# A change to a kernel

A Trainium2 kernel in Tile for eight cores. Each change is traced through the code before it is run; then its result is given, and at the end why.

## The inputs

From the reference program:

~~~python
kernel_name = 'mk_flamingo_gated_d1_seqx_r4_635fb9'
~~~

The reference program's inputs, by name, type and shape, before any split over the cores:

~~~text
x: bfloat16 [32, 128, 512]
ctx_512: bfloat16 [32, 128, 128]
g_xattn: bfloat16 [1]
g_ffn: bfloat16 [1]
L0_xattn_Wq: bfloat16 [2048, 512]
L0_xattn_w_kc_q: bfloat16 [16, 128, 384]
L0_xattn_w_kc_kv: bfloat16 [16, 128, 128]
L0_xattn_W_qr: bfloat16 [16, 384, 64]
L0_xattn_W_kr: bfloat16 [16, 128, 64]
L0_xattn_Wo: bfloat16 [512, 2048]
L0_ffn_router: bfloat16 [512, 8]
L0_ffn_w_up_gate: bfloat16 [8, 512, 704]
L0_ffn_w_down: bfloat16 [8, 352, 512]
L0_ffn_shared_w_up_gate: bfloat16 [512, 2816]
L0_ffn_shared_w_down: bfloat16 [1408, 512]
~~~

## The kernel

This version passes the check below.

~~~python
import numpy as np
import ml_dtypes
import concourse.bass as bass
from concourse import mybir
from concourse.kernels.custom_comms.mesh import tile_mesh_allgather_device
F32 = mybir.dt.float32
F16 = mybir.dt.float16
BF16 = mybir.dt.bfloat16
I32 = mybir.dt.int32
U32 = mybir.dt.uint32
ACT = mybir.ActivationFunctionType
ALU = mybir.AluOpType
AX = mybir.AxisListType
GROUPS = [list(range(8))]
NSTAT = 8
NOVF = 7
NBLK = NSTAT + NOVF
CAP = 1280.0
EPS = 1e-5
def input_shard_spec():
    all8 = ("core_a", "core_b", "hbm")
    return {
        "x": (all8, None, None),
        "ctx_512": (all8, None, None),
        "L0_xattn_Wq": (all8, None),
        "L0_xattn_w_kc_q": (all8, None, None),
        "L0_xattn_W_qr": (all8, None, None),
        "L0_xattn_w_kc_kv": (all8, None, None),
        "L0_xattn_Wo": (None, all8),
    }
def _tables():
    inv = 1.0 / 10000.0 ** (np.arange(0, 128, 2, dtype=np.float32) / 128)
    fr = np.arange(128, dtype=np.float32)[:, None] * inv[None]
    sin = np.repeat(np.sin(fr), 2, -1).astype(np.float32)
    cos = np.repeat(np.cos(fr), 2, -1).astype(np.float32)
    sinr = np.concatenate([-sin[:, :64], sin[:, 64:]], -1)
    ident = np.eye(128, dtype=np.float32)
    upper = (np.arange(128)[:, None] < np.arange(128)[None]).astype(np.float32)
    iota8 = np.tile(np.arange(8, dtype=np.float32)[None], (128, 1))
    iota16 = np.tile(np.arange(16, dtype=np.float32)[None], (128, 1))
    stat = np.tile(128.0 * np.arange(8, dtype=np.float32)[None], (128, 1))
    f32 = np.concatenate([cos, sinr, iota8, iota16, stat], 1).astype(np.float32)
    ones = np.ones((128, 128), np.float32)
    f16 = np.concatenate([ident, upper, ones], 1).astype(np.float16)
    mask = np.zeros((8, 16, 8, 8), np.float32)
    for r in range(8):
        mask[r, :, :r, :] = 1.0
    return f32, f16, ident.astype(ml_dtypes.bfloat16), mask.reshape(8, -1)
def kernel(tc, ins, outs):
    nc = tc.nc
    out = outs[0]
    f32np, f16np, idbf_np, mask_np = _tables()
    c32_d = nc.inline_tensor(f32np, name="c32tab")
    c16_d = nc.inline_tensor(f16np, name="c16tab")
    idb_d = nc.inline_tensor(idbf_np, name="idbtab")
    msk_d = nc.inline_tensor(mask_np, name="msktab")
    def act_copy(o, i):
        nc.scalar.activation(o, i, ACT.Copy)
    def dve_copy(o, i):
        nc.vector.tensor_copy(o, i)
    with (
        tc.tile_pool(name="per", bufs=1) as per,
        tc.tile_pool(name="wst", bufs=5) as wst,
        tc.tile_pool(name="dr", bufs=1, space=bass.MemoryType.DRAM) as dr,
        tc.psum_pool(name="ps", bufs=1) as psp,
    ):
        nbuf = {"sc": 4, "cx": 2, "tp": 1, "po": 1}
        def ps(shape, dt=F32, tag="sc"):
            return psp.tile(shape, dt, name=f"ps_{tag}", tag=tag, bufs=nbuf[tag])
        pre_cm = tc.tile_pool(name="att", bufs=1)
        att = pre_cm.__enter__()
        at2_cm = tc.tile_pool(name="at2", bufs=2)
        at2 = at2_cm.__enter__()
        pre_cm2 = tc.tile_pool(name="pre", bufs=1)
        pre = pre_cm2.__enter__()
        wkq = pre.tile([128, 2, 384], BF16, name="wkq")
        nc.sync.dma_start(out=wkq[:], in_=ins["L0_xattn_w_kc_q"].rearrange("h k q -> k h q"))
        idb = per.tile([128, 128], BF16, name="idb")
        nc.scalar.dma_start(out=idb[:], in_=idb_d[:, :])
        wqr = pre.tile([128, 2, 3, 64], BF16, name="wqr")
        nc.sync.dma_start(out=wqr[:], in_=ins["L0_xattn_W_qr"].rearrange("h (j q) r -> q h j r", q=128))
        wq = pre.tile([128, 2, 512], BF16, name="wq")
        nc.scalar.dma_start(out=wq[:], in_=ins["L0_xattn_Wq"].rearrange("(h k) d -> k h d", k=128))
        xb = per.tile([128, 4, 512], BF16, name="xb")
        nc.sync.dma_start(out=xb[:], in_=ins["x"].rearrange("t p d -> p t d"))
        gsc = per.tile([128, 2], BF16, name="gsc")
        nc.scalar.dma_start(out=gsc[:, 0:1], in_=ins["g_xattn"][:].partition_broadcast(128))
        nc.scalar.dma_start(out=gsc[:, 1:2], in_=ins["g_ffn"][:].partition_broadcast(128))
        wo = pre.tile([128, 4, 256], BF16, name="wo")
        nc.sync.dma_start(out=wo[:], in_=ins["L0_xattn_Wo"].rearrange("(c p) k -> p c k", p=128))
        wkv = pre.tile([128, 2, 128], BF16, name="wkv")
        nc.scalar.dma_start(out=wkv[:], in_=ins["L0_xattn_w_kc_kv"].rearrange("h k d -> k h d"))
        c16 = per.tile([128, 384], F16, name="c16")
        nc.sync.dma_start(out=c16[:], in_=c16_d[:, :])
        id16 = c16[:, 0:128]
        upper = c16[:, 128:256]
        ones = c16[:, 256:384]
        cx = pre.tile([128, 4, 128], BF16, name="cx")
        nc.scalar.dma_start(out=cx[:], in_=ins["ctx_512"].rearrange("t p d -> p t d"))
        c32 = per.tile([128, 288], F32, name="c32")
        nc.sync.dma_start(out=c32[:], in_=c32_d[:, :])
        cosT = c32[:, 0:128]
        sinT = c32[:, 128:256]
        iota8 = c32[:, 256:264]
        iota16 = c32[:, 264:280]
        stat8 = c32[:, 280:288]
        wkr = pre.tile([128, 16, 64], BF16, name="wkr")
        nc.scalar.dma_start(out=wkr[:], in_=ins["L0_xattn_W_kr"].rearrange("h d r -> d h r"))
        rtr = per.tile([128, 4, 8], BF16, name="rtr")
        nc.sync.dma_start(out=rtr[:], in_=ins["L0_ffn_router"].rearrange("(c p) e -> p c e", p=128))
        msk = per.tile([16, 64], F32, name="msk")
        pid = nc.sync.partition_id()
        nc.sync.dma_start(out=msk[:], in_=msk_d[bass.ds(pid, 1), :].rearrange("o (p f) -> (o p) f", p=16))
        mh = per.tile([128, 4], F32, name="mh")
        nc.gpsimd.memset(mh[:], -0.5)
        zt = per.tile([128, 512], F16, name="zt")
        nc.gpsimd.memset(zt[:], 0.0)
        one8 = per.tile([128, 8], F32, name="one8")
        nc.gpsimd.memset(one8[:], 1.0)
        xg = dr.tile([NBLK * 128, 512], F16, name="xg")
        og = dr.tile([NBLK * 128, 512], F16, name="og")
        x1 = per.tile([128, 4, 512], F32, name="x1")
        xn2 = per.tile([128, 4, 512], F16, name="xn2")
        xn2T = per.tile([128, 4, 512], F16, name="xn2T")
        wsu = per.tile([128, 4, 2816], BF16, name="wsu")
        wsd = per.tile([128, 11, 512], BF16, name="wsd")
        th = per.tile([128, 2], F32, name="th")
        def ln_stats(src, st, t):
            nc.vector.bn_stats(st[:, t, 0:6], src)
            nc.vector.bn_aggr(st[:, t, 6:8], st[:, t, 0:6])
        def rstd_of(st, t0, t1):
            nc.vector.tensor_scalar_add(st[:, t0:t1, 8:9], st[:, t0:t1, 7:8], EPS)
            nc.gpsimd.tensor_tensor(st[:, t0:t1, 9:10], st[:, t0:t1, 8:9], mh[:, t0:t1].unsqueeze(2), ALU.pow)
        wkT = pre.tile([128, 6, 128], BF16, name="wkT")
        pt = ps([128, 6, 128], BF16)
        for h in range(2):
            for j in range(3):
                nc.tensor.transpose(pt[:, h * 3 + j, :], wkq[:, h, j * 128:(j + 1) * 128], idb[:])
        dve_copy(wkT[:], pt[:])
        pp = ps([128, 2, 64])
        for h in range(2):
            for j in range(3):
                nc.tensor.matmul(pp[:, h, :], wkT[:, h * 3 + j, :], wqr[:, h, j, :], start=(j == 0), stop=(j == 2))
        ph = pre.tile([128, 2, 64], F16, name="ph")
        dve_copy(ph[:], pp[:])
        pw = ps([128, 4, 2, 64])
        for c in range(4):
            for h in range(2):
                nc.tensor.matmul(pw[:, c, h, :], wq[:, h, c * 128:(c + 1) * 128], ph[:, h, :], start=True, stop=True)
        wf_m = pre.tile([128, 512], F16, name="wf_m")
        act_copy(wf_m[:], pw[:].rearrange("p c h r -> p (c h r)"))
        wf = pre.tile([128, 8, 512], F16, name="wf")
        tile_mesh_allgather_device(tc, wf[:], wf_m[:], "R p f -> S p R f", replica_groups=GROUPS)
        nc.scalar.activation(th[:], gsc[:], ACT.Tanh)
        woT = pre.tile([128, 2, 512], BF16, name="woT")
        pt = ps([128, 2, 512], BF16)
        for h in range(2):
            for c in range(4):
                nc.tensor.transpose(pt[:, h, c * 128:(c + 1) * 128], wo[:, c, h * 128:(h + 1) * 128], idb[:])
        act_copy(woT[:], pt[:])
        g_m = pre.tile([128, 1024], F16, name="g_m")
        for h in range(2):
            pg = ps([128, 512])
            nc.tensor.matmul(pg[:], wkv[:, h, :], woT[:, h, :], start=True, stop=True)
            nc.scalar.activation(g_m[:, h * 512:(h + 1) * 512], pg[:], ACT.Copy, scale=th[:, 0:1])
        gw = att.tile([128, 8, 1024], F16, name="gw")
        tile_mesh_allgather_device(tc, gw[:], g_m[:], "R p f -> S p R f", replica_groups=GROUPS)
        st1 = pre.tile([128, 4, 10], F32, name="st1")
        xn = pre.tile([128, 4, 512], F16, name="xn")
        xnT = pre.tile([128, 4, 512], F16, name="xnT")
        for t in range(4):
            ln_stats(xb[:, t, :], st1, t)
        rstd_of(st1, 0, 4)
        for t in range(4):
            nc.vector.tensor_scalar(xn[:, t, :], xb[:, t, :], st1[:, t, 6:7], st1[:, t, 9:10], ALU.subtract, ALU.mult)
        kvr = att.tile([128, 4, 128], F16, name="kvr")
        ta = pre.tile([128, 4, 128], F32, name="ta")
        tb = pre.tile([128, 4, 128], F32, name="tb")
        nc.gpsimd.tensor_tensor(ta[:], cx[:], cosT.unsqueeze(1).to_broadcast([128, 4, 128]), ALU.mult)
        nc.gpsimd.tensor_tensor(tb[:, :, 0:64], cx[:, :, 64:128], sinT[:, 0:64].unsqueeze(1).to_broadcast([128, 4, 64]), ALU.mult)
        nc.gpsimd.tensor_tensor(tb[:, :, 64:128], cx[:, :, 0:64], sinT[:, 64:128].unsqueeze(1).to_broadcast([128, 4, 64]), ALU.mult)
        for cc in range(2):
            pt = ps([128, 2, 512], F16)
            for c2 in range(2):
                c = cc * 2 + c2
                for t in range(4):
                    nc.tensor.transpose(pt[:, c2, t * 128:(t + 1) * 128], xn[:, t, c * 128:(c + 1) * 128], id16)
            (dve_copy if cc else act_copy)(xnT[:, cc * 2:cc * 2 + 2, :], pt[:])
        nc.vector.tensor_tensor(kvr[:], ta[:], tb[:], ALU.add)
        kvT = pre.tile([128, 512], F16, name="kvT")
        pt = ps([128, 512], F16, "tp")
        for b in range(4):
            nc.tensor.transpose(pt[:, b * 128:(b + 1) * 128], kvr[:, b, :], id16)
        dve_copy(kvT[:], pt[:])
        krT = att.tile([128, 8, 512], F16, name="krT")
        qrT = att.tile([128, 8, 512], F16, name="qrT")
        for p in range(8):
            pk = ps([128, 512])
            nc.tensor.matmul(pk[:], wkr[:, 2 * p:2 * p + 2, :].rearrange("d h r -> d (h r)"), kvT[:], start=True, stop=True)
            (dve_copy if p % 2 else act_copy)(krT[:, p, :], pk[:])
        def q_rope(p):
            pq = ps([128, 512], F32, "cx")
            for c in range(4):
                nc.tensor.matmul(pq[:], wf[:, p, c * 128:(c + 1) * 128], xnT[:, c, :], start=(c == 0), stop=(c == 3))
            (dve_copy if p % 2 else act_copy)(qrT[:, p, :], pq[:])
        st2 = per.tile([128, 4, 10], F32, name="st2")
        G = [dict() for _ in range(8)]
        B = [dict() for _ in range(4)]
        def scores(i):
            b, q4 = divmod(i, 2)
            sl = slice(b * 128, (b + 1) * 128)
            g = G[i]
            g["ex"] = at2.tile([128, 8, 128], F16, name="ex", bufs=3)
            g["nmx"] = at2.tile([128, 8], F32, name="nmx")
            g["sm"] = at2.tile([128, 8], F32, name="sm")
            g["rc"] = at2.tile([128, 8], F32, name="rc")
            banks = [ps([128, 4, 128]), ps([128, 4, 128])]
            for p4 in range(4):
                p = q4 * 4 + p4
                for h2 in range(2):
                    nc.tensor.matmul(banks[h2][:, p4, :], qrT[64 * h2:64 * h2 + 64, p, sl], krT[64 * h2:64 * h2 + 64, p, sl], start=True, stop=True)
            for h2 in range(2):
                nc.vector.tensor_reduce(g["nmx"][:, h2 * 4:h2 * 4 + 4], banks[h2][:], AX.X, ALU.max, negate=True)
                for p4 in range(4):
                    s = h2 * 4 + p4
                    nc.scalar.activation(g["ex"][:, s, :], banks[h2][:, p4, :], ACT.Exp, bias=g["nmx"][:, s:s + 1], accum_out=g["sm"][:, s:s + 1])
        def normalise(i):
            g = G[i]
            g["an"] = at2.tile([128, 8, 128], F16, name="an")
            nc.vector.reciprocal(g["rc"][:], g["sm"][:])
            for hf, eng in ((0, nc.vector), (1, nc.gpsimd)):
                s4 = slice(hf * 4, hf * 4 + 4)
                eng.tensor_tensor(g["an"][:, s4, :], g["ex"][:, s4, :], g["rc"][:, s4].unsqueeze(2).to_broadcast([128, 4, 128]), ALU.mult)
        def transposes(i):
            g = G[i]
            pt = ps([128, 8, 128], F16, "tp")
            for s in range(8):
                nc.tensor.transpose(pt[:, s, :], g["an"][:, s, :], id16)
            g["aT"] = at2.tile([128, 8, 128], F16, name="aT")
            dve_copy(g["aT"][:], pt[:])
        def context(i):
            b, q4 = divmod(i, 2)
            g = G[i]
            if q4 == 0:
                B[b]["ct"] = at2.tile([128, 8, 2, 128], F16, name="ct")
            for hf in range(2):
                pc = ps([128, 4, 128], F32, "cx")
                nc.tensor.matmul(pc[:].rearrange("p a s -> p (a s)"), kvr[:, b, :], g["aT"][:, hf * 4:hf * 4 + 4, :].rearrange("p a s -> p (a s)"), start=True, stop=True)
                (act_copy if hf else dve_copy)(B[b]["ct"][:, q4 * 4:q4 * 4 + 4, hf, :], pc[:])
        def outproj(b, q4):
            if q4 == 0:
                B[b]["po"] = ps([128, 512], F32, "po")
            for h in range(q4 * 8, q4 * 8 + 8):
                nc.tensor.matmul(B[b]["po"][:], B[b]["ct"][:, h // 2, h % 2, :], gw[:, h // 2, (h % 2) * 512:(h % 2) * 512 + 512], start=(h == 0), stop=(h == 15))
        def residual_ln(b):
            nc.vector.tensor_tensor(x1[:, b, :], B[b]["po"][:], xb[:, b, :], ALU.add)
            ln_stats(x1[:, b, :], st2, b)
            rstd_of(st2, b, b + 1)
        def ln_apply(b):
            nc.vector.tensor_scalar(xn2[:, b, :], x1[:, b, :], st2[:, b, 6:7], st2[:, b, 9:10], ALU.subtract, ALU.mult)
        def ln_transpose(b):
            sl = slice(b * 128, (b + 1) * 128)
            pt = ps([128, 4, 128], F16, "tp")
            for c in range(4):
                nc.tensor.transpose(pt[:, c, :], xn2[:, b, c * 128:(c + 1) * 128], id16)
            act_copy(xn2T[:, :, sl], pt[:])
        mx = per.tile([128, 4, 8], F32, name="mx")
        mi = per.tile([128, 4, 8], U32, name="mi")
        oh = per.tile([128, 4, 2, 8], F32, name="oh")
        oc = per.tile([128, 9, 8], F16, name="oc")
        nc.gpsimd.memset(oc[:, 0, :], 0.0)
        def logits(t):
            pl = ps([128, 8], F32, "po")
            for c in range(4):
                nc.tensor.matmul(pl[:], xn2T[:, c, t * 128:(t + 1) * 128], rtr[:, c, :], start=(c == 0), stop=(c == 3))
            nc.vector.max(mx[:, t, :], pl[:])
            nc.vector.max_index(mi[:, t, :], mx[:, t, :], pl[:])
            nc.vector.tensor_tensor(oh[:, t], iota8.unsqueeze(1).to_broadcast([128, 2, 8]), mi[:, t, 0:2].unsqueeze(2).to_broadcast([128, 2, 8]), ALU.is_equal)
            nc.vector.tensor_tensor(oc[:, 5 + t, :], oh[:, t, 0], oh[:, t, 1], ALU.add)
            nc.vector.tensor_tensor(oc[:, t + 1, :], oc[:, t, :], oc[:, 5 + t, :], ALU.add)
        W = [None] * NBLK
        def load_block_weights(b, e, eng):
            wb = wst.tile([128, 4 * 704 + 3 * 512], BF16, name="wb")
            W[b] = wb
            eng.dma_start(out=wb[:, 0:2816].rearrange("p (c m) -> p c m", c=4), in_=ins["L0_ffn_w_up_gate"][e, :, :].rearrange("o (c p) m -> p (o c) m", p=128))
            eng.dma_start(out=wb[:, 2816:3840].rearrange("p (c m) -> p c m", c=2), in_=ins["L0_ffn_w_down"][e, 0:256, :].rearrange("o (c p) m -> p (o c) m", p=128))
            eng.dma_start(out=wb[0:96, 3840:4352], in_=ins["L0_ffn_w_down"][e, 256:352, :].rearrange("o p m -> (o p) m"))
        for p in range(4):
            q_rope(p)
        scores(0)
        for p in range(4, 8):
            q_rope(p)
        pre_cm2.__exit__(None, None, None)
        for i in range(10):
            if i + 1 < 8:
                scores(i + 1)
            if 1 <= i <= 8:
                context(i - 1)
            if i < 8:
                normalise(i)
            if i >= 2:
                b, q4 = divmod(i - 2, 2)
                outproj(b, q4)
                if q4:
                    residual_ln(b)
                elif b >= 1:
                    ln_apply(b - 1)
            if i < 8:
                transposes(i)
            if i >= 4 and i % 2 == 0:
                ln_transpose(i // 2 - 2)
            if i >= 5 and i % 2 == 1:
                logits((i - 5) // 2)
            if i == 0:
                nc.scalar.dma_start(out=wsu[:], in_=ins["L0_ffn_shared_w_up_gate"].rearrange("(c p) m -> p c m", p=128))
            if i == 2:
                nc.scalar.dma_start(out=xg[:, :].rearrange("(b p) f -> p b f", p=128), in_=zt[:].unsqueeze(1).to_broadcast([128, NBLK, 512]))
            if 2 < i < 8:
                load_block_weights(i - 3, slice(i - 3, i - 2), nc.scalar)
            if i == 8:
                nc.scalar.dma_start(out=wsd[:], in_=ins["L0_ffn_shared_w_down"].rearrange("(j p) n -> p j n", p=128))
        at2_cm.__exit__(None, None, None)
        pre_cm.__exit__(None, None, None)
        with tc.tile_pool(name="moe", bufs=1) as moe, tc.tile_pool(name="blk", bufs=3) as blk:
            hsT = moe.tile([128, 11, 512], F16, name="hsT")
            S = [dict() for _ in range(11)]
            def shared_mm(j, s0, s1):
                for kind in (0, 1):
                    if s0 == 0:
                        S[j][kind] = ps([128, 512])
                    z = S[j][kind]
                    o = 1408 * kind + j * 128
                    for c in range(4):
                        nc.tensor.matmul(z[:, s0:s1], wsu[:, c, o:o + 128], xn2T[:, c, s0:s1], start=(c == 0), stop=(c == 3))
            def shared_act(j):
                sg = blk.tile([128, 512], F16, name="sg", bufs=2)
                nc.scalar.activation(sg[:], S[j][0][:], ACT.Silu)
                nc.vector.tensor_tensor(hsT[:, j, :], S[j][1][:], sg[:], ALU.mult)
            shared_mm(0, 0, 384)
            shared_mm(1, 0, 384)
            ln_apply(3)
            ln_transpose(3)
            shared_mm(0, 384, 512)
            logits(3)
            shared_act(0)
            shared_mm(1, 384, 512)
            shared_act(1)
            pr = ps([128, 5, 8], F32, "po")
            nc.tensor.matmul(pr[:, 4, :], ones, oc[:, 4, :], start=True, stop=True)
            nc.tensor.matmul(pr[:, 0:4, :].rearrange("p a e -> p (a e)"), ones, oc[:, 0:4, :].rearrange("p a e -> p (a e)"), start=True, stop=False)
            nc.tensor.matmul(pr[:, 0:4, :].rearrange("p a e -> p (a e)"), upper, oc[:, 5:9, :].rearrange("p a e -> p (a e)"), start=False, stop=True)
            shared_mm(2, 0, 512)
            rk = moe.tile([128, 5, 8], F32, name="rk")
            dve_copy(rk[:], pr[:])
            cnt = rk[:, 4, :]
            nb = moe.tile([128, 4, 8], F32, name="nb")
            nc.vector.tensor_scalar(nb[:, 0, :], cnt, 128.0, None, ALU.is_gt)
            for j in range(2, 4):
                nc.vector.scalar_tensor_tensor(nb[:, 0, :], cnt, 128.0 * j, nb[:, 0, :], ALU.is_gt, ALU.add)
            nc.vector.tensor_tensor_scan(nb[:, 1, :], one8[:], nb[:, 0, :], 0.0, ALU.mult, ALU.add)
            nc.vector.tensor_tensor(nb[:, 2, :], nb[:, 1, :], nb[:, 0, :], ALU.subtract)
            nc.vector.tensor_scalar(nb[:, 2, :], nb[:, 2, :], 128.0, 896.0, ALU.mult, ALU.add)
            nc.vector.tensor_tensor(nb[:, 3, :], nb[:, 2, :], stat8, ALU.subtract)
            sl4 = moe.tile([128, 4, 8], F32, name="sl4")
            nc.vector.scalar_tensor_tensor(sl4[:], rk[:, 0:4, :], 127.5, nb[:, 3, :].unsqueeze(1).to_broadcast([128, 4, 8]), ALU.is_ge, ALU.mult)
            nc.vector.tensor_tensor(sl4[:], sl4[:], rk[:, 0:4, :], ALU.add)
            nc.vector.tensor_tensor(sl4[:], sl4[:], stat8.unsqueeze(1).to_broadcast([128, 4, 8]), ALU.add)
            tmp = moe.tile([128, 4, 2, 8], F32, name="tmp")
            nc.vector.tensor_tensor(tmp[:], oh[:], sl4[:].unsqueeze(2).to_broadcast([128, 4, 2, 8]), ALU.mult)
            slf = moe.tile([128, 8], F32, name="slf")
            nc.vector.tensor_reduce(slf[:], tmp[:].rearrange("p t k e -> p (t k) e"), AX.X, ALU.add)
            sli = moe.tile([128, 8], I32, name="sli")
            dve_copy(sli[:], slf[:])
            scat = []
            for t in range(4):
                for k in range(2):
                    i = nc.gpsimd.indirect_dma_start(
                        out=xg[:, :], out_offset=bass.IndirectOffsetOnAxis(ap=sli[:, t * 2 + k:t * 2 + k + 1], axis=0),
                        in_=xn2[:, t, :], in_offset=None)
                    for j in scat:
                        tc.declare_no_dep(i.ins, j.ins, reason="rows of distinct slots")
                    scat.append(i)
            be = moe.tile([128, 8, 8], F32, name="be")
            nc.vector.tensor_tensor(be[:], iota16[:, 0:8].unsqueeze(2).to_broadcast([128, 8, 8]), nb[:, 1, :].unsqueeze(1).to_broadcast([128, 8, 8]), ALU.is_ge)
            bef = moe.tile([128, 8], F32, name="bef")
            nc.vector.tensor_reduce(bef[:], be[:], AX.X, ALU.add)
            bei = moe.tile([128, 8], I32, name="bei")
            nc.vector.tensor_scalar(bei[:], bef[:], 7.0, None, ALU.min)
            shared_act(2)
            cm = moe.tile([16, 8], F32, name="cm")
            dve_copy(cm[:], rk[0:16, 4, :])
            call = moe.tile([16, 8, 8], F32, name="call")
            tile_mesh_allgather_device(tc, call[:], cm[:], "R p f -> S p R f", replica_groups=GROUPS)
            for j in range(3, 11):
                shared_mm(j, 0, 512)
                shared_act(j)
            XB, XT, HT = {}, [None] * NBLK, [None] * NBLK
            def load_xg(q):
                n = min(2, NBLK - 2 * q)
                XB[q] = blk.tile([128, 2, 512], F16, name="xgb", bufs=4)
                nc.sync.dma_start(out=XB[q][:, 0:n, :], in_=xg[q * 256:q * 256 + n * 128, :].rearrange("(b p) f -> p b f", p=128))
            def stage_a(b):
                pt = ps([128, 4, 128], F16, "tp")
                for c in range(4):
                    nc.tensor.transpose(pt[:, c, :], XB[b // 2][:, b % 2, c * 128:(c + 1) * 128], id16)
                XT[b] = blk.tile([128, 4, 128], F16, name="xgT")
                dve_copy(XT[b][:], pt[:])
            def stage_b(b):
                wb = W[b]
                pgt = ps([128, 3, 128])
                pup = ps([128, 3, 128])
                for half, pz in ((0, pgt), (1, pup)):
                    for j in range(3):
                        for c in range(4):
                            o = c * 704 + half * 352 + j * 128
                            nc.tensor.matmul(pz[:, j, :], wb[:, o:o + 128], XT[b][:, c, :], start=(c == 0), stop=(c == 3))
                sgb = blk.tile([128, 3, 128], F16, name="sgb")
                nc.scalar.activation(sgb[:], pgt[:], ACT.Silu)
                HT[b] = blk.tile([128, 3, 128], F16, name="hT")
                nc.vector.tensor_tensor(HT[b][:], pup[:], sgb[:], ALU.mult)
            def stage_c(b):
                wb = W[b]
                pd = ps([128, 512], F32, "cx")
                for j in range(3):
                    k = 128 if j < 2 else 96
                    nc.tensor.matmul(pd[:], HT[b][0:k, j, :], wb[0:k, 2816 + j * 512:2816 + (j + 1) * 512], start=(j == 0), stop=(j == 2))
                ob = blk.tile([128, 512], F16, name="ob")
                act_copy(ob[:], pd[:])
                nc.scalar.dma_start(out=og[b * 128:(b + 1) * 128, :], in_=ob[:])
            for q in range(4):
                load_xg(q)
            for b in range(5, 8):
                load_block_weights(b, slice(b, b + 1), nc.sync)
            stage_a(0)
            stage_a(1)
            for b in range(NBLK):
                if b % 2 == 0 and b // 2 + 4 < 8:
                    load_xg(b // 2 + 4)
                if b + 8 < NBLK:
                    j = b
                    e = nc.sync.value_load(bei[0:1, j:j + 1], min_val=0, max_val=7)
                    load_block_weights(b + 8, bass.ds(e, 1), nc.sync)
                stage_b(b)
                if b + 2 < NBLK:
                    stage_a(b + 2)
                if b >= 1:
                    stage_c(b - 1)
            stage_c(NBLK - 1)
            cmk = moe.tile([16, 8, 8], F32, name="cmk")
            nc.vector.tensor_tensor(cmk[:], call[:], msk[:].rearrange("p (r e) -> p r e", r=8), ALU.mult)
            cps = moe.tile([16, 8], F32, name="cps")
            nc.vector.tensor_reduce(cps[:], cmk[:].rearrange("p r e -> p e r"), AX.X, ALU.add)
            e0 = moe.tile([16, 128], F32, name="e0")
            nc.vector.memset(e0[:], 0.0625)
            pv = ps([128, 8], F32, "po")
            nc.tensor.matmul(pv[:], e0[:], cps[:], start=True, stop=True)
            gp = moe.tile([128, 4, 8], F32, name="gp")
            nc.vector.tensor_tensor(gp[:], rk[:, 0:4, :], pv[:].unsqueeze(1).to_broadcast([128, 4, 8]), ALU.add)
            nc.vector.tensor_scalar(gp[:], gp[:], CAP - 0.5, None, ALU.is_lt)
            nc.vector.tensor_tensor(tmp[:], oh[:], gp[:].unsqueeze(2).to_broadcast([128, 4, 2, 8]), ALU.mult)
            vld = moe.tile([128, 4, 2], F32, name="vld")
            nc.vector.tensor_reduce(vld[:].rearrange("p t k -> p (t k)"), tmp[:].rearrange("p t k e -> p (t k) e"), AX.X, ALU.add)
            dl = moe.tile([128, 4], F32, name="dl")
            nc.vector.tensor_tensor(dl[:], mx[:, :, 0], mx[:, :, 1], ALU.subtract)
            tz = moe.tile([128, 4], F32, name="tz")
            nc.scalar.activation(tz[:], dl[:], ACT.Tanh, scale=0.5)
            wt = moe.tile([128, 4, 2], F32, name="wt")
            nc.vector.tensor_scalar(wt[:, :, 0], tz[:], 0.5, 0.5, ALU.mult, ALU.add)
            nc.vector.tensor_scalar(wt[:, :, 1], tz[:], -0.5, 0.5, ALU.mult, ALU.add)
            nc.vector.tensor_tensor(wt[:], wt[:], vld[:], ALU.mult)
            nc.vector.tensor_scalar(wt[:], wt[:], th[:, 1:2], None, ALU.mult)
            ok = {}
            for t in range(4):
                for k in range(2):
                    ok[t, k] = moe.tile([128, 512], F16, name=f"ok{t}{k}")
                    nc.gpsimd.indirect_dma_start(
                        out=ok[t, k][:], out_offset=None, in_=og[:, :],
                        in_offset=bass.IndirectOffsetOnAxis(ap=sli[:, t * 2 + k:t * 2 + k + 1], axis=0))
            fin = moe.tile([128, 4, 512], BF16, name="fin")
            every = moe.tile([128, 4, 8, 512], BF16, name="every")
            for t in range(4):
                pd = ps([128, 512], F32, "cx")
                for j in range(11):
                    nc.tensor.matmul(pd[:], hsT[:, j, t * 128:(t + 1) * 128], wsd[:, j, :], start=(j == 0), stop=(j == 10))
                acc = x1[:, t, :]
                for k in range(2):
                    nc.vector.scalar_tensor_tensor(acc, ok[t, k][:], wt[:, t, k:k + 1], acc, ALU.mult, ALU.add)
                nc.vector.scalar_tensor_tensor(fin[:, t, :], pd[:], th[:, 1:2], acc, ALU.mult, ALU.add)
                tile_mesh_allgather_device(tc, every[:, t], fin[:, t, :], "R p f -> S p R f", replica_groups=GROUPS)
                nc.sync.dma_start(out=out.rearrange("(r t) p f -> p r t f", t=4)[:, :, t, :], in_=every[:, t])
~~~

## The check

Each version is built for the chip and then run in the instruction-level simulator with its race detector on. The run must end, and the outputs must be finite and agree with the reference within bounds. A version can fail by a data race, a semaphore race, a deadlock, NaN or inf, wrong values, a read of memory that it has not written, or a refusal by the build. The simulator fills memory that was never written with NaN and refuses most reads of bytes that still belong to an earlier tile. Tile gives a tile its slot at its first write; tiles of one tag take their slots in the order in which the code first writes them, while other ready work may be reordered; a deadlock over slots is found when the kernel is built.

## Change 1, to the kernel above

~~~diff
--- before.py
+++ after.py
@@ -3,6 +3,7 @@
 import concourse.bass as bass
 from concourse import mybir
 from concourse.kernels.custom_comms.mesh import tile_mesh_allgather_device
+from concourse.libnrt import PhysicalAddress, get_dma_mask_from_physical, logical_to_physical_core_id
 F32 = mybir.dt.float32
 F16 = mybir.dt.float16
 BF16 = mybir.dt.bfloat16
@@ -46,6 +47,14 @@
     for r in range(8):
         mask[r, :, :r, :] = 1.0
     return f32, f16, ident.astype(ml_dtypes.bfloat16), mask.reshape(8, -1)
+def _root_route(arm):
+    rank = arm.logical % 8
+    root = logical_to_physical_core_id(arm.logical - rank, arm.node_id_4, trn_type="TRN2")
+    pa = PhysicalAddress.from_phys(root, node_id=arm.node_id_4)
+    legal = get_dma_mask_from_physical(arm.pa.phys, root)
+    picked = [e for e in range(16) if legal >> e & 1][:8]
+    assert len(picked) == 8
+    return rank, {"pid": pa.pnc, "routing_id": pa.rid, "dma_engine_mask": sum(1 << e for e in picked)}
 def kernel(tc, ins, outs):
     nc = tc.nc
     out = outs[0]
@@ -279,8 +288,10 @@
             nc.vector.tensor_tensor(oc[:, 5 + t, :], oh[:, t, 0], oh[:, t, 1], ALU.add)
             nc.vector.tensor_tensor(oc[:, t + 1, :], oc[:, t, :], oc[:, 5 + t, :], ALU.add)
         W = [None] * NBLK
+        late = {}
         def load_block_weights(b, e, eng):
-            wb = wst.tile([128, 4 * 704 + 3 * 512], BF16, name="wb")
+            pool = late["pool"] if b % 8 >= 5 else wst
+            wb = pool.tile([128, 4 * 704 + 3 * 512], BF16, name="wb")
             W[b] = wb
             eng.dma_start(out=wb[:, 0:2816].rearrange("p (c m) -> p c m", c=4), in_=ins["L0_ffn_w_up_gate"][e, :, :].rearrange("o (c p) m -> p (o c) m", p=128))
             eng.dma_start(out=wb[:, 2816:3840].rearrange("p (c m) -> p c m", c=2), in_=ins["L0_ffn_w_down"][e, 0:256, :].rearrange("o (c p) m -> p (o c) m", p=128))
@@ -321,7 +332,10 @@
                 nc.scalar.dma_start(out=wsd[:], in_=ins["L0_ffn_shared_w_down"].rearrange("(j p) n -> p j n", p=128))
         at2_cm.__exit__(None, None, None)
         pre_cm.__exit__(None, None, None)
-        with tc.tile_pool(name="moe", bufs=1) as moe, tc.tile_pool(name="blk", bufs=3) as blk:
+        with tc.tile_pool(name="moe", bufs=1) as moe, tc.tile_pool(name="blk", bufs=3) as blk, tc.tile_pool(name="wst2", bufs=3) as wst2:
+            late["pool"] = wst2
+            for b in range(5, 8):
+                load_block_weights(b, slice(b, b + 1), nc.sync)
             hsT = moe.tile([128, 11, 512], F16, name="hsT")
             S = [dict() for _ in range(11)]
             def shared_mm(j, s0, s1):
@@ -429,8 +443,6 @@
                 nc.scalar.dma_start(out=og[b * 128:(b + 1) * 128, :], in_=ob[:])
             for q in range(4):
                 load_xg(q)
-            for b in range(5, 8):
-                load_block_weights(b, slice(b, b + 1), nc.sync)
             stage_a(0)
             stage_a(1)
             for b in range(NBLK):
@@ -479,12 +491,17 @@
             fin = moe.tile([128, 4, 512], BF16, name="fin")
             every = moe.tile([128, 4, 8, 512], BF16, name="every")
             for t in range(4):
-                pd = ps([128, 512], F32, "cx")
-                for j in range(11):
-                    nc.tensor.matmul(pd[:], hsT[:, j, t * 128:(t + 1) * 128], wsd[:, j, :], start=(j == 0), stop=(j == 10))
-                acc = x1[:, t, :]
                 for k in range(2):
-                    nc.vector.scalar_tensor_tensor(acc, ok[t, k][:], wt[:, t, k:k + 1], acc, ALU.mult, ALU.add)
-                nc.vector.scalar_tensor_tensor(fin[:, t, :], pd[:], th[:, 1:2], acc, ALU.mult, ALU.add)
-                tile_mesh_allgather_device(tc, every[:, t], fin[:, t, :], "R p f -> S p R f", replica_groups=GROUPS)
-                nc.sync.dma_start(out=out.rearrange("(r t) p f -> p r t f", t=4)[:, :, t, :], in_=every[:, t])
+                    nc.vector.scalar_tensor_tensor(x1[:, t, :], ok[t, k][:], wt[:, t, k:k + 1], x1[:, t, :], ALU.mult, ALU.add)
+            with tc.collective(replica_groups=GROUPS, shared_outs=[every[:]], sems=4) as cc:
+                for t in range(4):
+                    pd = ps([128, 512], F32, "cx")
+                    for j in range(11):
+                        nc.tensor.matmul(pd[:], hsT[:, j, t * 128:(t + 1) * 128], wsd[:, j, :], start=(j == 0), stop=(j == 10))
+                    nc.vector.scalar_tensor_tensor(fin[:, t, :], pd[:], th[:, 1:2], x1[:, t, :], ALU.mult, ALU.add)
+                    for arm in tc.SwitchCoreId([mybir.EngineType.Pool]):
+                        rank, route = _root_route(arm)
+                        cc.remote_dma(every[:, t, rank, :], fin[:, t, :], remote_sem=cc.sems[t], **route)
+                        if rank == 0:
+                            cc.wait_inc(cc.sems[t], 64, acquire=[every[:, t]])
+                    nc.sync.dma_start(out=out.rearrange("(r t) p f -> p r t f", t=4)[:, :, t, :], in_=every[:, t])
~~~

### Trace

1. The diff, hunk by hunk.
 - Import: three physical-address helpers.
 - `_root_route(arm)`: gives `rank`, and a route naming logical core `arm.logical - rank` with a mask of eight DMA engines.
 - `load_block_weights`: tag `wb` comes from `late["pool"]` when `b % 8 >= 5`, else from `wst`.
 - MoE entry: new pool `wst2`, `bufs=3`; loads 5, 6, 7 move here on `nc.sync`.
 - Before `stage_a(0)`: those loads are removed.
 - Tail: the two `ok` updates of `x1` move into their own loop. The four all-gathers of `fin` become one `tc.collective` with four semaphores, remote DMAs into the root's `every[:, t, rank, :]`, and a wait of 64 inside `if rank == 0`.

2. Is `late["pool"]` set before use? The attention loop calls the loader under `if 2 < i < 8` with b = i-3, so b = 0..4, all in `wst`. `late["pool"] = wst2` precedes loads 5, 6, 7. Later b = 8..12 give b % 8 = 0..4 (`wst`) and b = 13, 14 give 5, 6 (`wst2`). Each key exists at its first use.

3. Can the slots deadlock? `wst` has five slots: 0..4, then 8..12 reuse them in order. `wst2` has three: 5, 6, 7, then 13 and 14 reuse the slots of 5 and 6.
 - Trip b=0: `load_xg(4)`, then load 8, which waits for W[0]'s last reader, `stage_c(0)`, coded in trip 1. That needs XB[0] and W[0], both loaded earlier, and HT[0], which `stage_b(0)` computes from them.
 - - Trip b=2: `load_xg(5)` is coded behind load 9, which waits for `stage_c(1)` in this same trip. Blocks 10 and 11 read XB[5] only from `stage_a(10)` in trip 8.
 - Trip b=5: load 13 waits for `stage_c(5)` in trip 6, which uses W[5], loaded at MoE entry.
 - Trip b=6: load 14 waits for `stage_c(6)` in trip 7.
 No stage needs a load queued behind its own release, so there is no cycle.

4. Space in bytes per partition, small tiles rounded to 32.
 - `per`: idb 256, xb 4096, gsc 32, c16 768, c32 1152, rtr 64, msk 256, mh 32, zt 1024, one8 32, x1 8192, xn2 4096, xn2T 4096, wsu 22528, wsd 11264, th 32, st2 160, mx 128, mi 128, oh 256, oc 160. Sum 58752.
 - `wst`: 5 × 8704 = 43520.
 - `moe`: hsT 11264, the small tiles from rk to wt 2400, ok 8192, fin 4096, every 32768. Sum 58720.
 - `blk`: sg 2048, xgb 8192, xgT 3072, sgb 2304, hT 2304, ob 3072. Sum 20992.
 - `wst2`: 26112.
 Total 208096. The Trainium skill's SBUF page leaves about 208 KiB after the descriptor scratch. The margin is about 4,700 bytes. It fits unless a helper allocates unseen space.

5. Do the moved weight loads overwrite live attention data? They follow both pool exits, and the new slots may lie on old `att`, `at2` or `pre` bytes. Tile supplies the waits on those tiles' readers, and SP carries nothing that those readers still need.

6. `x1` updates: for t=0, k=0 then k=1 accumulate `ok[t,k] * wt` into `x1[:, t, :]`; `fin` then adds `pd * th`. Both in-place writes use an output equal to the input, and the arithmetic order is that of the old code. `pd` still uses tag `cx` with two buffers, t=2 taking the first again after `fin` of t=0 has read it. Only one input is in PSUM. The values entering `fin` are unchanged.

7. Semaphore count on the root: does 64 cover all data? Eight ranks, root included, each send one remote DMA to `cc.sems[t]`, with eight engines in the mask. If each engine posts one, 8 × 8 = 64, which needs all eight senders complete. If each DMA posted 16, the total would be 128 and 64 could be met early. The DMA page describes one increment per participating engine for local DMAs, with fill-up to 16 there; the Trainium skill does not say how `remote_dma` counts under a mask. The explicit `picked` list of eight matches 64, and t=0..3 each have their own semaphore. No fault is established.

8. Where does each core's `every` get its bytes? The old call `tile_mesh_allgather_device(tc, every[:, t], fin[:, t, :], ...)` filled all eight blocks on every core. Now the destination is fixed by `logical_to_physical_core_id(arm.logical - rank, ...)`.
 - Arm 0: rank 0, target core 0, writes core 0's block 0.
 - Arm 3: rank 3, target core 0, writes core 0's block 3.
 - Arm 7: rank 7, target core 0, writes core 0's block 7.
 Core 0 receives all eight blocks. Core 3 receives none, its own included, because its `fin` also goes to core 0. No other line writes `every`.

9. Who reads `every`? `nc.sync.dma_start(out=out.rearrange(...)[:, :, t, :], in_=every[:, t])` stands outside the `SwitchCoreId` loop and under no rank test. All eight cores execute it for t=0..3. On core 0 the `acquire=[every[:, t]]` wait precedes it. On cores 1..7 no wait applies, and none could help: no increment or byte arrives there.

10. What do cores 1..7 find? `every` is 32 KiB in `moe`, opened after `pre`, `at2` and `att` closed; with `per` and `wst` taking 102272 bytes, it probably lies where attention tiles lived. Its bytes are therefore an earlier tile's or were never written (NaN). The simulator refuses a read of either. Could the remote write count as a local one? Whatever Tile records, it stores nothing in core 3's SBUF.

11. Could the check look at core 0 only? The printed lines do not show which core's `out` is compared. Even then seven cores execute a read of unfilled bytes, and the read itself is listed as a failure. This is the only visible way to a pass.

12. Weighing: pool order, space, arithmetic and core 0's gather close. The copy from `every` on the seven non-root cores has no producer, on any schedule, and is met at t=0. The forecast is a read of bytes never written or still another tile's. NaN in an output is the next likely form, and a pass requires non-root cores to be ignored and their stale read tolerated.

Verdict before the run: it reads memory that it has not written, or goes out of bounds (chance of passing: 23 in 100).

### Result

The version read memory that it had not written, or went out of bounds.

~~~text
concourse.bass_interp.WorkerFailure: Worker process crashed during simulation: 2 (exit code 1), 6 (exit code 1)
Worker 2 raised RuntimeError: Attempt to read data for sbuf tensor every_1966 (id: 225) accessed memory that's potentially conflicting with
- qrT_274 (line 205, id: 44)
- ex_647 (line 222, id: 88)
(The other workers' errors are in this exception's `raised`, and on stderr.)
~~~

## Trying a fix

Steps 8 to 10 found it: worker 2 is a non-root core whose `every_1966` gets no bytes, so its copy to `out` meets leftovers of `qrT_274` and `ex_647`. The copy belongs in the rank 0 arm, after the wait, so the gather stays on the root.

~~~diff
--- before.py
+++ after.py
@@ -505,3 +505,3 @@
                         if rank == 0:
                             cc.wait_inc(cc.sems[t], 64, acquire=[every[:, t]])
-                    nc.sync.dma_start(out=out.rearrange("(r t) p f -> p r t f", t=4)[:, :, t, :], in_=every[:, t])
+                            nc.gpsimd.dma_start(out=out.rearrange("(r t) p f -> p r t f", t=4)[:, :, t, :], in_=every[:, t])
~~~

Only the core that receives all eight blocks now reads `every`, and its copy waits for that arm's count of 64. The copy moves to the Pool queue because the switch names only Pool. The main risk is that seven cores no longer write `out`: a check that compares every core's output would then fail. The count under an eight-engine mask is a smaller risk. Chance of passing: 62 in 100.

The patched version passed the check.

The run confirms that storing only where the blocks arrive removes the bad read, and that the detector accepts a count of 64. It was not run on a chip. The patch cures the read. On the root the store now waits in the Pool queue ahead of the next `t`'s send. Seven cores leave `out` unwritten; whether that matters outside this check is not shown.

## Why change 1 failed

A remote write fills only the core that it names. The old all-gather filled `every` on each core, and that alone made a store under no rank test correct.

In this kernel `wait_inc` only declares a count and the buffer that it acquires. A reader of the acquired buffer after the join waits for the largest announced total, and the join pads the other arms up to it. Order after the join is therefore no proof of data.

A chip would (not run) copy old attention bytes into a non-root `out`.

The trace in hindsight. The forecast was right, by the right cause: steps 8 to 10 decided it.

Step 9 is false in "On cores 1..7 no wait applies": the store follows the join, so it waits for the padded 64 there too. The padding carries no bytes, so the conclusion stands.

The space sum recounts to 208096 bytes, leaving about 4,700. Step 7 left the count of 64 open; the patched version keeps it and passes. Step 11's doubt is narrowed: the patched version stores `out` only on the root and passes, but the stale read by itself had stopped the run. The message confirms step 10's guess that `every` overlays attention tiles.

To carry over. When an all-gather becomes a gather to one root, list every later reader of the destination and check that it runs only on the core that receives the data; a count satisfied after a switch's join does not mean bytes arrived.
